# A change to a kernel

A Trainium2 kernel in Tile. Each change is traced through the code before it is run; then its result is given, and at the end why.

## The reference

~~~python
import numpy as np
import jax
import jax.numpy as jnp
def _softmax(x, axis=-1):
    return jax.nn.softmax(x, axis=axis)
def _gelu(x):
    return jax.nn.gelu(x, approximate=True)
def _silu(x):
    return jax.nn.silu(x)
def _sigmoid(x):
    return jax.nn.sigmoid(x)
def _layernorm(x, axis=-1, eps=1e-05):
    m = jnp.mean(x, axis=axis, keepdims=True)
    v = jnp.var(x, axis=axis, keepdims=True)
    return (x - m) / jnp.sqrt(v + eps)
def _scatter_add(tgt, idx, src, axis=0):
    return tgt.at[idx].add(src)
def _segment_sum(src, seg, n):
    return jax.ops.segment_sum(src, seg, n)
kernel_name = 'mk_sandwich_d1_jaxref_r4_343e3b'
def setup_inputs(seed: int=0):
    np.random.seed(seed)
    _w = jnp.asarray
    def _L0_attn_setup():
        import jax, jax.numpy as jnp
        import numpy as np
        H = 16
        G = 4
        THETA = 10000.0
        def _rope(x, cos, sin):
            x0 = x[..., ::2]
            x1 = x[..., 1::2]
            r0 = x0 * cos - x1 * sin
            r1 = x0 * sin + x1 * cos
            return jnp.stack([r0, r1], axis=-1).reshape(x.shape)
        key = jax.random.key(seed)
        ks = jax.random.split(key, 5)
        B, S, D = (2, 512, 256)
        return {'x': jax.random.normal(ks[0], (B, S, D), jnp.float32), 'Wq': jax.random.normal(ks[1], (D, D), jnp.float32) * 0.02, 'Wk': jax.random.normal(ks[2], (D, D // G), jnp.float32) * 0.02, 'Wv': jax.random.normal(ks[3], (D, D // G), jnp.float32) * 0.02, 'Wo': jax.random.normal(ks[4], (D, D), jnp.float32) * 0.02}
    _L0_attn_in = _L0_attn_setup()
    def _L0_ffn_setup():
        import jax, jax.numpy as jnp
        import numpy as np
        THRESH_FACTOR = 0.7
        def ternary_quantize(w):
            delta = THRESH_FACTOR * jnp.mean(jnp.abs(w))
            return jnp.where(w > delta, 1.0, jnp.where(w < -delta, -1.0, 0.0)).astype(w.dtype)
        key = jax.random.key(seed)
        k1, k2, k3 = jax.random.split(key, 3)
        B, S, D_IN, D_OUT = (8, 1024, 256, 256)
        inp = {'input': jax.random.normal(k1, (B, S, D_IN), dtype=jnp.float32), 'weight': jax.random.normal(k2, (D_OUT, D_IN), dtype=jnp.float32) * (1.0 / np.sqrt(D_IN)), 'alpha': jnp.ones((1,), dtype=jnp.float32), 'bias': jax.random.normal(k3, (D_OUT,), dtype=jnp.float32) * (1.0 / np.sqrt(D_IN))}
        return inp
    _L0_ffn_in = _L0_ffn_setup()
    _d = {'L0_attn_x': _L0_attn_in['x'], 'L0_attn_Wq': _L0_attn_in['Wq'], 'L0_attn_Wk': _L0_attn_in['Wk'], 'L0_attn_Wv': _L0_attn_in['Wv'], 'L0_attn_Wo': _L0_attn_in['Wo'], 'L0_ffn_weight': _L0_ffn_in['weight'], 'L0_ffn_alpha': _L0_ffn_in['alpha'], 'L0_ffn_bias': _L0_ffn_in['bias']}
    _x0 = _d['L0_attn_x']
    _d['L0_attn_x'] = jax.random.normal(jax.random.fold_in(jax.random.key(seed), 1), (8, 1024, 256), dtype=_x0.dtype)
    del _x0
    return _d
def reference(L0_attn_x, L0_attn_Wq, L0_attn_Wk, L0_attn_Wv, L0_attn_Wo, L0_ffn_weight, L0_ffn_alpha, L0_ffn_bias):
    def _L0_attn_ref(x, Wq, Wk, Wv, Wo):
        import jax, jax.numpy as jnp
        import numpy as np
        H = 16
        G = 4
        THETA = 10000.0
        def _rope(x, cos, sin):
            x0 = x[..., ::2]
            x1 = x[..., 1::2]
            r0 = x0 * cos - x1 * sin
            r1 = x0 * sin + x1 * cos
            return jnp.stack([r0, r1], axis=-1).reshape(x.shape)
        B, S, D = x.shape
        hd = D // H
        Hkv = H // G
        q = x @ Wq
        k = x @ Wk
        v = x @ Wv
        k = jnp.repeat(k.reshape(B, S, Hkv, hd), G, axis=2)
        v = jnp.repeat(v.reshape(B, S, Hkv, hd), G, axis=2)
        inv = 1.0 / THETA ** (jnp.arange(0, D, 2, dtype=jnp.float32) / D)
        ang = jnp.arange(S, dtype=jnp.float32)[:, None] * inv[None, :]
        q = _rope(q, jnp.cos(ang)[None], jnp.sin(ang)[None])
        angk = ang[:, :hd // 2]
        k = _rope(k, jnp.cos(angk)[None, :, None, :], jnp.sin(angk)[None, :, None, :])
        q = q.reshape(B, S, H, hd).transpose(0, 2, 1, 3)
        k = k.transpose(0, 2, 1, 3)
        v = v.transpose(0, 2, 1, 3)
        scores = jnp.einsum('bhqd,bhkd->bhqk', q, k) / jnp.sqrt(jnp.float32(D))
        p = jax.nn.softmax(scores, axis=-1)
        o = jnp.einsum('bhqk,bhkd->bhqd', p, v)
        o = o.transpose(0, 2, 1, 3).reshape(B, S, D)
        return o @ Wo
    def _L0_ffn_ref(input, weight, alpha, bias):
        import jax, jax.numpy as jnp
        import numpy as np
        THRESH_FACTOR = 0.7
        def ternary_quantize(w):
            delta = THRESH_FACTOR * jnp.mean(jnp.abs(w))
            return jnp.where(w > delta, 1.0, jnp.where(w < -delta, -1.0, 0.0)).astype(w.dtype)
        w_ternary = ternary_quantize(weight)
        w_eff = w_ternary * alpha
        out = jnp.einsum('bsd,od->bso', input, w_eff) + bias
        return out
    x = L0_attn_x
    x = x + _layernorm(_L0_attn_ref(_layernorm(x, axis=-1), L0_attn_Wq, L0_attn_Wk, L0_attn_Wv, L0_attn_Wo), axis=-1)
    x = x + _layernorm(_L0_ffn_ref(_layernorm(x, axis=-1), L0_ffn_weight, L0_ffn_alpha, L0_ffn_bias), axis=-1)
    return x
_drawn_inputs = setup_inputs
def setup_inputs(seed=0):
    import zlib
    import numpy as np
    out = dict(_drawn_inputs(seed))
    spreads = {}
    factors = {'L0_attn_Wq': 3.738, 'L0_attn_Wk': 3.697, 'L0_ffn_bias': 8.0}
    for name, (base, spread) in spreads.items():
        noise = np.random.default_rng([zlib.crc32(name.encode()), seed]).standard_normal(out[name].shape)
        drawn = base * np.exp(spread * noise) if base else spread * noise
        out[name] = jnp.asarray(drawn.astype(out[name].dtype))
    for name, factor in factors.items():
        out[name] = (out[name] * factor).astype(out[name].dtype)
    return out
~~~

## The kernel

This version passes the check below.

~~~python
from contextlib import ExitStack
import concourse.bass as bass
import concourse.tile as tile
from concourse import mybir
from concourse.masks import make_identity
from concourse._compat import with_exitstack
F32 = mybir.dt.float32
F32R = mybir.dt.float32r
AF = mybir.ActivationFunctionType
ALU = mybir.AluOpType
AX = mybir.AxisListType
PSUM = bass.MemoryType.PSUM
DRAM = bass.MemoryType.DRAM
P = 128
H = 16
HKV = 4
G = H // HKV
HD = 16
UT = 4
UQ = UT * P
EPS = 1e-5
THRESH_FACTOR = 0.7
@with_exitstack
def kernel_body(
    ctx: ExitStack,
    tc: tile.TileContext,
    x: bass.AP,
    w_q: bass.AP,
    w_k: bass.AP,
    w_v: bass.AP,
    w_o: bass.AP,
    ffn_w: bass.AP,
    alpha: bass.AP,
    bias: bass.AP,
    cos: bass.AP,
    sin: bass.AP,
    out: bass.AP,
):
    nc = tc.nc
    B, S, D = x.shape
    DK = HKV * HD
    ROT = D + DK
    QKV = ROT + DK
    ND = D // P
    NK = S // P
    UPB = S // UQ
    NU = B * UPB
    const = ctx.enter_context(tc.tile_pool(name="const", bufs=1))
    xp = ctx.enter_context(tc.tile_pool(name="xp", bufs=2))
    small = ctx.enter_context(tc.tile_pool(name="small", bufs=4))
    work = ctx.enter_context(tc.tile_pool(name="work", bufs=2))
    qkp = ctx.enter_context(tc.tile_pool(name="qkp", bufs=1))
    qsp = ctx.enter_context(tc.tile_pool(name="qsp", bufs=2))
    ep = ctx.enter_context(tc.tile_pool(name="ep", bufs=5))
    avp = ctx.enter_context(tc.tile_pool(name="avp", bufs=6))
    tailp = ctx.enter_context(tc.tile_pool(name="tailp", bufs=1))
    dram = ctx.enter_context(tc.tile_pool(name="dram", bufs=3, space=DRAM))
    ps_sc = ctx.enter_context(tc.tile_pool(name="ps_sc", bufs=3, space=PSUM))
    ps_av = ctx.enter_context(tc.tile_pool(name="ps_av", bufs=1, space=PSUM))
    ps_m = ctx.enter_context(tc.tile_pool(name="ps_m", bufs=1, space=PSUM))
    def load_x(u, tag, bufs):
        b, half = divmod(u, UPB)
        t = xp.tile([P, UT, D], F32, tag=tag, name=f"{tag}_{u}", bufs=bufs)
        nc.sync.dma_start(
            out=t, in_=x[b, half * UQ : (half + 1) * UQ, :].rearrange("(t p) d -> p t d", p=P)
        )
        return t
    x_sb = {0: load_x(0, "x", 2)}
    ident = const.tile([P, P], F32, name="ident")
    make_identity(nc, ident)
    ident_r = const.tile([P, P], F32R, name="ident_r")
    nc.vector.tensor_copy(ident_r, ident)
    wqkv = const.tile([P, ND, QKV], F32, name="wqkv")
    for src, lo, n in ((w_q, 0, D), (w_k, D, DK), (w_v, ROT, DK)):
        nc.scalar.dma_start(
            out=wqkv[:, :, lo : lo + n], in_=src.rearrange("(c p) n -> p c n", p=P)
        )
    cos_sb = const.tile([P, NK, ROT // 2], F32, name="cos_sb")
    sin_sb = const.tile([P, NK, ROT], F32, name="sin_sb")
    for half in range(UPB):
        ts = slice(half * UT, (half + 1) * UT)
        nc.sync.dma_start(out=cos_sb[:, ts, :], in_=cos[:, ts, :])
        nc.sync.dma_start(out=sin_sb[:, ts, :], in_=sin[:, ts, :])
        if half == 0:
            x_sb[1] = load_x(1, "x", 2)
    wo_sb = const.tile([P, ND, D], F32, name="wo_sb")
    nc.scalar.dma_start(out=wo_sb, in_=w_o.rearrange("(c p) n -> p c n", p=P))
    bias_bc = const.tile([P, D], F32, name="bias_bc")
    nc.scalar.dma_start(out=bias_bc, in_=bias.partition_broadcast(P))
    alpha_bc = const.tile([P, 1], F32, name="alpha_bc")
    nc.scalar.dma_start(out=alpha_bc, in_=alpha.partition_broadcast(P))
    mhalf = const.tile([P, UT], F32, name="mhalf")
    nc.gpsimd.memset(mhalf, -0.5)
    k_st, v_aug = [], []
    for i in range(3):
        k_st.append(const.tile([P, 2, S], F32R, name=f"k_st{i}"))
        v_aug.append(const.tile([P, NK, HKV, 32], F32, name=f"v_aug{i}"))
    def fill_constant_parts(i):
        for a in range(2):
            nc.gpsimd.memset(k_st[i][64 * a + 32 : 64 * a + 64].bitcast(F32), -1.0)
        nc.gpsimd.memset(v_aug[i], 1.0)
    spare = [True]
    def psum(shape, name, dtype=F32):
        if spare[0]:
            return ps_sc.tile(shape, dtype, tag="sc", name=name)
        return ps_m.tile(shape, dtype, tag="m", name=name)
    wt = const.tile([P, ND, D], F32R, name="wt")
    def prepare_ffn_weight():
        ones = work.tile([P, P], F32, tag="xn", name="ones")
        nc.gpsimd.memset(ones, 1.0)
        fw = tailp.tile([P, ND, D], F32, tag="a", name="fw")
        nc.scalar.dma_start(out=fw, in_=ffn_w.rearrange("(c p) d -> p c d", p=P))
        part = small.tile([P, 1], F32, tag="part", name="part")
        nc.vector.tensor_reduce(part, fw, AX.XY, ALU.add, apply_absolute_value=True)
        tot = psum([P, 1], "tot")
        nc.tensor.matmul(tot, ones, part, start=True, stop=True)
        delta = small.tile([P, 2], F32, tag="delta", name="delta")
        nc.vector.tensor_scalar(
            delta[:, 0:1], tot, 1.0 / (D * D), THRESH_FACTOR, ALU.mult, ALU.mult
        )
        nc.vector.tensor_scalar(delta[:, 1:2], delta[:, 0:1], -1.0, None, ALU.mult)
        up = tailp.tile([P, ND, D], F32, tag="xn2", name="up")
        down = tailp.tile([P, ND, D], F32, tag="x1", name="down")
        nc.vector.tensor_scalar(up, fw, delta[:, 0:1], None, ALU.is_gt)
        nc.vector.tensor_scalar(down, fw, delta[:, 1:2], None, ALU.is_lt)
        nc.vector.tensor_tensor(up, up, down, ALU.subtract)
        pt = psum([P, ND, D], "pt_w")
        for oc in range(ND):
            for dc in range(ND):
                nc.tensor.transpose(
                    pt[:, dc, oc * P : (oc + 1) * P], up[:, oc, dc * P : (dc + 1) * P], ident
                )
        nc.vector.tensor_copy(wt, pt)
    def ln_stats(mv, src, t):
        st = small.tile([P, 6], F32, tag="bnst", name="bnst")
        nc.vector.bn_stats(st, src)
        nc.vector.bn_aggr(mv[:, t, :], st)
    def ln_scales(mv):
        sc = small.tile([P, 2, UT], F32, tag="lnsc", name="lnsc")
        nc.gpsimd.tensor_scalar(sc[:, 0, :], mv[:, :, 0], -1.0, 0.0, ALU.mult, ALU.add)
        ve = small.tile([P, UT], F32, tag="lnve", name="lnve")
        nc.gpsimd.tensor_scalar(ve, mv[:, :, 1], EPS, 1.0, ALU.add, ALU.mult)
        nc.gpsimd.tensor_tensor(sc[:, 1, :], ve, mhalf, ALU.pow)
        return sc
    def ln_apply(dst, src, sc, t):
        nc.gpsimd.tensor_scalar(
            dst, src, sc[:, 0, t : t + 1], sc[:, 1, t : t + 1], ALU.add, ALU.mult
        )
    def new_mv(name):
        return small.tile([P, UT, 2], F32, tag="mv", name=name)
    def transposed(src, tag, name, split=False):
        pt = psum([P, 2, ND, P], f"pt_{name}")
        for t in range(2):
            for c in range(ND):
                nc.tensor.transpose(pt[:, t, c, :], src[:, t, c * P : (c + 1) * P], ident)
        if not split:
            dst = work.tile([P, 2, ND, P], F32, tag=tag, name=name)
            nc.scalar.copy(dst, pt)
            return dst
        hi = work.tile([P, 2, ND, P], F32R, tag=tag + "h", name=name + "h")
        lo = work.tile([P, 2, ND, P], F32R, tag=tag + "l", name=name + "l")
        nc.scalar.copy(hi, pt)
        nc.vector.tensor_tensor(lo, pt, hi.bitcast(F32), ALU.subtract)
        return hi, lo
    q_st, dq = {}, {}
    class Project:
        def __init__(self, u):
            self.u = u
            self.b, self.half = divmod(u, UPB)
            self.xt = {}
            mv = new_mv(f"mv0_{u}")
            for t in range(UT):
                ln_stats(mv, x_sb[u][:, t, :], t)
            self.sc = ln_scales(mv)
            self.rot = qkp.tile([P, UT, ROT], F32, tag="rot", name=f"rot_{u}")
            self.hi = qkp.tile([P, 3, UQ], F32R, tag="hi", name=f"hi_{u}")
            self.lo = qkp.tile([P, 3, UQ], F32R, tag="lo", name=f"lo_{u}")
        def x(self, p):
            u = self.u
            xn = work.tile([P, 2, D], F32, tag="xn", name=f"xn_{u}_{p}")
            for t in range(2):
                ln_apply(xn[:, t, :], x_sb[u][:, 2 * p + t, :], self.sc, 2 * p + t)
            self.xt[p] = transposed(xn, "xt", f"xt_{u}_{p}")
        def p(self, t):
            u, ts, xt = self.u, self.half * UT + t, self.xt[t // 2]
            pq = psum([P, QKV], f"pq_{u}_{t}")
            for c in range(ND):
                nc.tensor.matmul(
                    pq, xt[:, t % 2, c, :], wqkv[:, c, :], start=(c == 0), stop=(c == ND - 1)
                )
            t1 = work.tile([P, ROT], F32, tag="t1", name=f"t1_{u}_{t}")
            t2 = work.tile([P, ROT], F32, tag="t2", name=f"t2_{u}_{t}")
            nc.vector.tensor_tensor(
                t1.rearrange("p (i e) -> p i e", e=2),
                pq[:, :ROT].rearrange("p (i e) -> p i e", e=2),
                cos_sb[:, ts, :].unsqueeze(2).to_broadcast([P, ROT // 2, 2]),
                ALU.mult,
            )
            nc.vector.tensor_tensor(
                t2[:, 0::2], pq[:, 1:ROT:2], sin_sb[:, ts, 0::2], ALU.mult
            )
            nc.vector.tensor_tensor(
                t2[:, 1::2], pq[:, 0:ROT:2], sin_sb[:, ts, 1::2], ALU.mult
            )
            nc.scalar.copy(
                v_aug[self.b % 3][:, ts, :, 0:HD],
                pq[:, ROT:].rearrange("p (r d) -> p r d", d=HD),
            )
            nc.gpsimd.tensor_tensor(self.rot[:, t, :], t1, t2, ALU.add)
        def q(self, p):
            u = self.u
            tok = slice(2 * p * P, 2 * (p + 1) * P)
            pt = psum([P, ND, 2, P], f"ptq_{u}_{p}")
            for c in range(ND):
                for t in range(2):
                    nc.tensor.transpose(
                        pt[:, c, t, :], self.rot[:, 2 * p + t, c * P : (c + 1) * P], ident
                    )
            qt = work.tile([P, ND, 2 * P], F32, tag="qt", name=f"qt_{u}_{p}")
            nc.scalar.copy(qt, pt.rearrange("p c t k -> p c (t k)"))
            hi, lo = self.hi[:, 0:ND, tok], self.lo[:, 0:ND, tok]
            nc.gpsimd.tensor_scalar(hi, qt, 1.0, 0.0, ALU.mult, ALU.add)
            nc.gpsimd.tensor_tensor(lo, qt, hi.bitcast(F32), ALU.subtract)
        def k(self):
            u = self.u
            pt = psum([DK, UQ], f"ptk_{u}")
            for t in range(UT):
                nc.tensor.transpose(pt[:, t * P : (t + 1) * P], self.rot[:, t, D:ROT], ident)
            qt = work.tile([P, UQ], F32, tag="qt", name=f"kt_{u}")
            nc.scalar.copy(qt[:DK], pt)
            hi, lo = self.hi[:DK, ND, :], self.lo[:DK, ND, :]
            nc.gpsimd.tensor_scalar(hi, qt[:DK], 1.0, 0.0, ALU.mult, ALU.add)
            nc.gpsimd.tensor_tensor(lo, qt[:DK], hi.bitcast(F32), ALU.subtract)
            dk, dq[u] = [], []
            for i, part in enumerate((self.hi, self.lo)):
                dk.append(dram.tile([DK, UQ], F32, tag=f"dk{i}", name=f"dk{i}_{u}"))
                nc.sync.dma_start(out=dk[i], in_=part[0:DK, ND, :].bitcast(F32))
                dq[u].append(dram.tile([P, ND, UQ], F32, tag=f"dq{i}", name=f"dq{i}_{u}"))
                nc.sync.dma_start(out=dq[u][i], in_=part[:, 0:ND, :].bitcast(F32))
            keys = slice(self.half * UQ, (self.half + 1) * UQ)
            for band, i in enumerate((0, 1, 0)):
                for a in range(2):
                    rows = slice(64 * a + HD * band, 64 * a + HD * band + HD)
                    nc.sync.dma_start(
                        out=k_st[self.b % 3][rows, :, keys].bitcast(F32),
                        in_=dk[i].rearrange("(r a d) t -> a d r t", a=2, d=HD)[a],
                    )
    def stack_queries(u):
        q_st[u] = qsp.tile([P, G, 2, UQ], F32R, tag="qs", name=f"qs_{u}")
        for band, i in enumerate((0, 0, 1)):
            for a in range(2):
                rows = slice(64 * a + HD * band, 64 * a + HD * band + HD)
                nc.sync.dma_start(
                    out=q_st[u][rows].bitcast(F32),
                    in_=dq[u][i][64 * a : 64 * a + 64].rearrange("(j d) c t -> d j c t", d=HD),
                )
    mx = {}
    NROW = 3 * HD
    def max_half(n, r2):
        i, m = divmod(n, NK)
        u, j = divmod(i, G)
        ch, t = divmod(m, UT)
        ks = k_st[(u // UPB) % 3]
        if m == 0 and r2 == 0:
            mx[i] = small.tile([P, 2, UT, 2, 2], F32, tag="mx", name=f"mx_{i}")
        sc = ps_sc.tile([P, 2, 512], F32, tag="sc", name=f"sm_{i}_{m}_{r2}")
        for a in range(2):
            rows = slice(64 * a, 64 * a + NROW)
            nc.tensor.matmul(
                sc[:, a, :],
                q_st[u][rows, j, r2, t * P : (t + 1) * P],
                ks[rows, r2, ch * 512 : (ch + 1) * 512],
                start=True,
                stop=True,
            )
        nc.vector.tensor_reduce(mx[i][:, ch, t, :, r2], sc, AX.X, ALU.max)
    mhl = {}
    def shift_split(i):
        m = mx.pop(i)
        mc = small.tile([P, UT, 2, 2], F32, tag="mc", name=f"mc_{i}")
        nc.vector.tensor_tensor(mc, m[:, 0], m[:, 1], ALU.max)
        hl = mhl[i] = small.tile([P, UT, 2, 2, 2], F32R, tag="mhl", name=f"mhl_{i}")
        nc.vector.tensor_copy(hl[:, :, :, 0, :], mc)
        nc.vector.tensor_tensor(
            hl[:, :, :, 1, :], mc, hl[:, :, :, 0, :].bitcast(F32), ALU.subtract
        )
    def shift_rows(i):
        u, j = divmod(i, G)
        hl = mhl.pop(i)
        pm = psum([8, UQ], f"pm_{i}", F32R)
        for t in range(UT):
            nc.tensor.transpose(
                pm[:, t * P : (t + 1) * P],
                hl[:, t].rearrange("p a l r -> p (a l r)"),
                ident_r,
            )
        mh = work.tile([8, UQ], F32, tag="mh", name=f"mh_{i}")
        nc.scalar.copy(mh, pm.bitcast(F32))
        for a in range(2):
            for l in range(2):
                row, src = 64 * a + NROW + l, 4 * a + 2 * l
                nc.sync.dma_start(
                    out=q_st[u][row : row + 1, j, :, :].bitcast(F32), in_=mh[src : src + 2, :]
                )
    es, av_ps, av_sb = {}, {}, {}
    def exp_half(n, r2):
        i, kt = divmod(n, NK)
        u, j = divmod(i, G)
        ks = k_st[(u // UPB) % 3]
        sc = ps_sc.tile([P, 2, 512], F32, tag="sc", name=f"se_{i}_{kt}_{r2}")
        for a in range(2):
            rows = slice(64 * a, 64 * a + NROW + 2)
            nc.tensor.matmul(
                sc[:, a, :],
                ks[rows, r2, kt * P : (kt + 1) * P],
                q_st[u][rows, j, r2, :],
                start=True,
                stop=True,
            )
        e = es[n, r2] = ep.tile([P, 2, 512], F32, tag="e", name=f"e_{i}_{kt}_{r2}")
        nc.scalar.activation(e, sc, AF.Exp, scale=1.0 / D**0.5)
    def av_step(n):
        i, kt = divmod(n, NK)
        u, j = divmod(i, G)
        va = v_aug[(u // UPB) % 3]
        if kt == 0:
            av_ps[0] = ps_av.tile([P, UQ], F32, tag="av", name=f"av_{i}")
        e = [es.pop((n, r2)) for r2 in range(2)]
        for r in (1, 2, 3, 0):
            nc.tensor.matmul(
                av_ps[0][32 * r : 32 * r + 32, :],
                va[:, kt, r, :],
                e[r // 2][:, r % 2, :],
                start=(kt == 0),
                stop=(kt == NK - 1),
            )
        if kt == NK - 1:
            a = avp.tile([P, UQ], F32, tag="avsb", name=f"avsb_{i}")
            nc.scalar.copy(a, av_ps[0])
            av_sb[u, j] = a
    class Tail:
        def __init__(self, u):
            self.u = u
            self.xr = load_x(u, "xr", 1)
            self.a = tailp.tile([P, UT, D], F32, tag="a", name=f"a_{u}")
            self.mv = new_mv(f"mv1_{u}")
            self.on, self.ot, self.xs = {}, {}, {}
        def n(self, t):
            u = self.u
            pt = psum([P, G, HKV, 32], f"po_{u}_{t}")
            for j in range(G):
                nc.tensor.transpose(
                    pt[:, j].rearrange("p r d -> p (r d)"),
                    av_sb[u, j][:, t * P : (t + 1) * P],
                    ident,
                )
            rec = small.tile([P, G, HKV], F32, tag="rec", name=f"rec_{u}_{t}")
            nc.vector.reciprocal(rec, pt[:, :, :, HD])
            if t % 2 == 0:
                self.on[t // 2] = work.tile([P, 2, D], F32, tag="on", name=f"on_{u}_{t}")
            nc.vector.tensor_tensor(
                self.on[t // 2][:, t % 2, :].rearrange("p (r j d) -> p j r d", r=HKV, d=HD),
                pt[:, :, :, 0:HD],
                rec.unsqueeze(3).to_broadcast([P, G, HKV, HD]),
                ALU.mult,
            )
        def o(self, p):
            self.ot[p] = transposed(self.on[p], "ot", f"ot_{self.u}_{p}")
        def w(self, p):
            pa = psum([P, 2, D], f"pa_{self.u}_{p}")
            for t in range(2):
                for c in range(ND):
                    nc.tensor.matmul(
                        pa[:, t, :],
                        self.ot[p][:, t, c, :],
                        wo_sb[:, c, :],
                        start=(c == 0),
                        stop=(c == ND - 1),
                    )
            nc.scalar.copy(self.a[:, 2 * p : 2 * p + 2, :], pa)
            for t in range(2 * p, 2 * p + 2):
                ln_stats(self.mv, self.a[:, t, :], t)
            if p == 1:
                self.middle()
        def middle(self):
            u, a = self.u, self.a
            sc = ln_scales(self.mv)
            x1 = self.x1 = tailp.tile([P, UT, D], F32, tag="x1", name=f"x1_{u}")
            mv = new_mv(f"mv2_{u}")
            for t in range(UT):
                ln_apply(a[:, t, :], a[:, t, :], sc, t)
                nc.gpsimd.tensor_tensor(x1[:, t, :], a[:, t, :], self.xr[:, t, :], ALU.add)
                ln_stats(mv, x1[:, t, :], t)
            sc = ln_scales(mv)
            self.xn2 = tailp.tile([P, UT, D], F32, tag="xn2", name=f"xn2_{u}")
            for t in range(UT):
                ln_apply(self.xn2[:, t, :], x1[:, t, :], sc, t)
            self.ff = tailp.tile([P, UT, D], F32, tag="a", name=f"f_{u}")
            self.mv = new_mv(f"mv3_{u}")
        def x(self, p):
            self.xs[p] = transposed(
                self.xn2[:, 2 * p : 2 * p + 2, :], "xt2", f"xt2_{self.u}_{p}", split=True
            )
        def f(self, p):
            pf = psum([P, 2, D], f"pf_{self.u}_{p}")
            for t in range(2):
                for i in range(2 * ND):
                    nc.tensor.matmul(
                        pf[:, t, :],
                        self.xs[p][i // ND][:, t, i % ND, :],
                        wt[:, i % ND, :],
                        start=(i == 0),
                        stop=(i == 2 * ND - 1),
                    )
            f = self.ff[:, 2 * p : 2 * p + 2, :]
            nc.vector.scalar_tensor_tensor(
                f, pf, alpha_bc, bias_bc.unsqueeze(1).to_broadcast([P, 2, D]), ALU.mult, ALU.add
            )
            for t in range(2 * p, 2 * p + 2):
                ln_stats(self.mv, self.ff[:, t, :], t)
            if p == 1:
                self.end()
        def end(self):
            b, half = divmod(self.u, UPB)
            sc = ln_scales(self.mv)
            for t in range(UT):
                ln_apply(self.ff[:, t, :], self.ff[:, t, :], sc, t)
                nc.gpsimd.tensor_tensor(
                    self.x1[:, t, :], self.x1[:, t, :], self.ff[:, t, :], ALU.add
                )
            nc.sync.dma_start(
                out=out[b, half * UQ : (half + 1) * UQ, :].rearrange("(t p) d -> p t d", p=P),
                in_=self.x1,
            )
    LEAD = 12
    SPU = G * NK
    NSTEP = NU * SPU
    todo = {}
    def at(step, f, *args):
        todo.setdefault(max(step, -LEAD), []).append((f, args))
    projects, tails = {}, {}
    def begin_project(u):
        projects[u] = Project(u)
    def begin_tail(u):
        tails[u] = Tail(u)
    def part(of, u, name, *args):
        getattr(of[u], name)(*args)
    def load(u):
        x_sb[u] = load_x(u, "x", 2)
    P_PARTS = (("x", 0), ("x", 1), ("p", 0), ("p", 1), ("q", 0), ("p", 2), ("p", 3), ("q", 1), ("k",))
    T_PARTS = (
        (0, "n", 0), (2, "n", 1), (3, "o", 0), (5, "n", 2), (6, "w", 0), (8, "n", 3),
        (9, "o", 1), (11, "w", 1), (18, "x", 0), (20, "x", 1), (22, "f", 0), (24, "f", 1),
    )
    for u in range(2, NU):
        start = SPU * u - LEAD - 4 - 2 * SPU
        at(start - 8, load, u)
        at(start - 1, begin_project, u)
        for k, (name, *args) in enumerate(P_PARTS):
            at(start + 1 + (k * SPU) // len(P_PARTS), part, projects, u, name, *args)
        at(SPU * (u - 1) + 1, stack_queries, u)
    for u in range(NU - 1):
        start = SPU * (u + 1) + 2
        at(start - 1, begin_tail, u)
        for k, name, *args in T_PARTS:
            at(start + k, part, tails, u, name, *args)
    with tc.manual_schedule(engines={mybir.EngineType.PE}):
        begin_project(0)
        fill_constant_parts(0)
        begin_project(1)
        for u in range(2):
            for name, *args in P_PARTS:
                part(projects, u, name, *args)
            stack_queries(u)
        prepare_ffn_weight()
        fill_constant_parts(1)
        fill_constant_parts(2)
        spare[0] = False
        for n in range(-LEAD, NSTEP + 1):
            for r2 in range(2):
                if 0 <= n < NSTEP:
                    exp_half(n, r2)
                if n + LEAD < NSTEP:
                    max_half(n + LEAD, r2)
                if r2 == 0 and n > 0:
                    av_step(n - 1)
            if n + LEAD < NSTEP and (n + LEAD) % NK == NK - 1:
                shift_split((n + LEAD) // NK)
            if NK <= n + LEAD <= NSTEP and (n + LEAD) % NK == 0:
                shift_rows((n + LEAD) // NK - 1)
            for f, args in todo.pop(n, ()):
                f(*args)
        spare[0] = True
        begin_tail(NU - 1)
        for _, name, *args in T_PARTS:
            part(tails, NU - 1, name, *args)
def _tables(S, D, DK):
    import numpy as np
    inv = np.float32(1.0) / np.float32(10000.0) ** (
        np.arange(0, D, 2, dtype=np.float32) / np.float32(D)
    )
    ang = np.arange(S, dtype=np.float32)[:, None] * inv[None, :]
    ang = np.concatenate([ang] + [ang[:, : HD // 2]] * (DK // HD), axis=1)
    c, s = np.cos(ang), np.sin(ang)
    sin = np.stack([-s, s], axis=-1).reshape(S, D + DK)
    return [
        np.ascontiguousarray(a.reshape(S // P, P, -1).transpose(1, 0, 2)).astype(np.float32)
        for a in (c, sin)
    ]
_INS = [
    "L0_attn_x",
    "L0_attn_Wq",
    "L0_attn_Wk",
    "L0_attn_Wv",
    "L0_attn_Wo",
    "L0_ffn_weight",
    "L0_ffn_alpha",
    "L0_ffn_bias",
]
def kernel(**inputs):
    import numpy as np
    import concourse.bacc as bacc
    from concourse.bass_utils import run_bass_kernel_spmd
    nc = bacc.Bacc("TRN2", target_bir_lowering=False, num_devices=1)
    given = {name: np.ascontiguousarray(inputs[name]) for name in _INS}
    shape = given["L0_attn_x"].shape
    cos, sin = _tables(shape[1], shape[2], given["L0_attn_Wk"].shape[1])
    given["rope_cos"], given["rope_sin"] = cos, sin
    arrays, args = {}, []
    for name, a in given.items():
        arrays[f"in_{name}"] = a
        args.append(
            nc.dram_tensor(
                f"in_{name}", a.shape, mybir.dt.from_np(a.dtype), kind="ExternalInput"
            ).ap()
        )
    args.append(nc.dram_tensor("out_x", shape, F32, kind="ExternalOutput").ap())
    with tile.TileContext(nc, schedule_with_timeline_sim=True) as tc:
        kernel_body(tc, *args)
    r = run_bass_kernel_spmd(nc, [arrays], core_ids=[0])
    return r.results[0]["out_x"]
~~~

## The check

Each version is built for the chip and then run in the instruction-level simulator with its race detector on. The run must end, and the outputs must be finite and agree with the reference within bounds. A version can fail by a data race, a semaphore race, a deadlock, NaN or inf, wrong values, a read of memory that it has not written, or a refusal by the build. The simulator fills memory that was never written with NaN and refuses most reads of bytes that still belong to an earlier tile. Tile gives a tile its slot at its first write; tiles of one tag take their slots in the order in which the code first writes them, while other ready work may be reordered; a deadlock over slots is found when the kernel is built.

## Change 1, to the kernel above

~~~diff
--- before.py
+++ after.py
@@ -50,14 +50,13 @@
     small = ctx.enter_context(tc.tile_pool(name="small", bufs=4))
     work = ctx.enter_context(tc.tile_pool(name="work", bufs=2))
     qkp = ctx.enter_context(tc.tile_pool(name="qkp", bufs=1))
-    qsp = ctx.enter_context(tc.tile_pool(name="qsp", bufs=2))
-    ep = ctx.enter_context(tc.tile_pool(name="ep", bufs=5))
-    avp = ctx.enter_context(tc.tile_pool(name="avp", bufs=6))
+    ep = ctx.enter_context(tc.tile_pool(name="ep", bufs=4))
+    avp = ctx.enter_context(tc.tile_pool(name="avp", bufs=5))
     tailp = ctx.enter_context(tc.tile_pool(name="tailp", bufs=1))
     dram = ctx.enter_context(tc.tile_pool(name="dram", bufs=3, space=DRAM))
-    ps_sc = ctx.enter_context(tc.tile_pool(name="ps_sc", bufs=3, space=PSUM))
+    ps_mx = ctx.enter_context(tc.tile_pool(name="ps_mx", bufs=2, space=PSUM))
+    ps_e = ctx.enter_context(tc.tile_pool(name="ps_e", bufs=3, space=PSUM))
     ps_av = ctx.enter_context(tc.tile_pool(name="ps_av", bufs=1, space=PSUM))
-    ps_m = ctx.enter_context(tc.tile_pool(name="ps_m", bufs=1, space=PSUM))
     def load_x(u, tag, bufs):
         b, half = divmod(u, UPB)
         t = xp.tile([P, UT, D], F32, tag=tag, name=f"{tag}_{u}", bufs=bufs)
@@ -91,7 +90,11 @@
     nc.scalar.dma_start(out=alpha_bc, in_=alpha.partition_broadcast(P))
     mhalf = const.tile([P, UT], F32, name="mhalf")
     nc.gpsimd.memset(mhalf, -0.5)
-    k_st, v_aug = [], []
+    k_st, v_aug, q_st = [], [], []
+    for i in range(2):
+        q_st.append(const.tile([P, G, 2, UQ], F32R, name=f"q_st{i}"))
+        for a in range(2):
+            nc.vector.memset(q_st[i][64 * a + 32 : 64 * a + 64].bitcast(F32), 0.0)
     for i in range(3):
         k_st.append(const.tile([P, 2, S], F32R, name=f"k_st{i}"))
         v_aug.append(const.tile([P, NK, HKV, 32], F32, name=f"v_aug{i}"))
@@ -99,11 +102,13 @@
         for a in range(2):
             nc.gpsimd.memset(k_st[i][64 * a + 32 : 64 * a + 64].bitcast(F32), -1.0)
         nc.gpsimd.memset(v_aug[i], 1.0)
-    spare = [True]
+    spare = [1]
     def psum(shape, name, dtype=F32):
         if spare[0]:
-            return ps_sc.tile(shape, dtype, tag="sc", name=name)
-        return ps_m.tile(shape, dtype, tag="m", name=name)
+            spare[0] += 1
+            if spare[0] % 5 < 2:
+                return ps_mx.tile(shape, dtype, tag="sm", name=name)
+        return ps_e.tile(shape, dtype, tag="se", name=name)
     wt = const.tile([P, ND, D], F32R, name="wt")
     def prepare_ffn_weight():
         ones = work.tile([P, P], F32, tag="xn", name="ones")
@@ -148,21 +153,22 @@
         )
     def new_mv(name):
         return small.tile([P, UT, 2], F32, tag="mv", name=name)
-    def transposed(src, tag, name, split=False):
-        pt = psum([P, 2, ND, P], f"pt_{name}")
+    def transposed(src, tag, name):
+        pt = psum([P, 2, ND, P], f"pt_{name}", src.dtype)
         for t in range(2):
             for c in range(ND):
-                nc.tensor.transpose(pt[:, t, c, :], src[:, t, c * P : (c + 1) * P], ident)
-        if not split:
-            dst = work.tile([P, 2, ND, P], F32, tag=tag, name=name)
-            nc.scalar.copy(dst, pt)
-            return dst
-        hi = work.tile([P, 2, ND, P], F32R, tag=tag + "h", name=name + "h")
-        lo = work.tile([P, 2, ND, P], F32R, tag=tag + "l", name=name + "l")
-        nc.scalar.copy(hi, pt)
-        nc.vector.tensor_tensor(lo, pt, hi.bitcast(F32), ALU.subtract)
-        return hi, lo
-    q_st, dq = {}, {}
+                nc.tensor.transpose(
+                    pt[:, t, c, :],
+                    src[:, t, c * P : (c + 1) * P],
+                    ident if src.dtype == F32 else ident_r,
+                )
+        dst = work.tile([P, 2, ND, P], src.dtype, tag=tag, name=name)
+        nc.scalar.copy(dst, pt if src.dtype == F32 else pt.bitcast(F32))
+        return dst
+    def split(hi, lo, src):
+        nc.gpsimd.tensor_scalar(hi, src, 1.0, 0.0, ALU.mult, ALU.add)
+        nc.gpsimd.tensor_tensor(lo, src, hi.bitcast(F32), ALU.subtract)
+    dq = {}
     class Project:
         def __init__(self, u):
             self.u = u
@@ -171,16 +177,15 @@
             mv = new_mv(f"mv0_{u}")
             for t in range(UT):
                 ln_stats(mv, x_sb[u][:, t, :], t)
-            self.sc = ln_scales(mv)
+            sc = ln_scales(mv)
+            self.xn = qkp.tile([P, UT, D], F32, tag="xn", name=f"xn_{u}")
+            for t in range(UT):
+                ln_apply(self.xn[:, t, :], x_sb[u][:, t, :], sc, t)
             self.rot = qkp.tile([P, UT, ROT], F32, tag="rot", name=f"rot_{u}")
             self.hi = qkp.tile([P, 3, UQ], F32R, tag="hi", name=f"hi_{u}")
             self.lo = qkp.tile([P, 3, UQ], F32R, tag="lo", name=f"lo_{u}")
         def x(self, p):
-            u = self.u
-            xn = work.tile([P, 2, D], F32, tag="xn", name=f"xn_{u}_{p}")
-            for t in range(2):
-                ln_apply(xn[:, t, :], x_sb[u][:, 2 * p + t, :], self.sc, 2 * p + t)
-            self.xt[p] = transposed(xn, "xt", f"xt_{u}_{p}")
+            self.xt[p] = transposed(self.xn[:, 2 * p : 2 * p + 2, :], "xt", f"xt_{self.u}_{p}")
         def p(self, t):
             u, ts, xt = self.u, self.half * UT + t, self.xt[t // 2]
             pq = psum([P, QKV], f"pq_{u}_{t}")
@@ -188,25 +193,23 @@
                 nc.tensor.matmul(
                     pq, xt[:, t % 2, c, :], wqkv[:, c, :], start=(c == 0), stop=(c == ND - 1)
                 )
-            t1 = work.tile([P, ROT], F32, tag="t1", name=f"t1_{u}_{t}")
-            t2 = work.tile([P, ROT], F32, tag="t2", name=f"t2_{u}_{t}")
-            nc.vector.tensor_tensor(
-                t1.rearrange("p (i e) -> p i e", e=2),
-                pq[:, :ROT].rearrange("p (i e) -> p i e", e=2),
-                cos_sb[:, ts, :].unsqueeze(2).to_broadcast([P, ROT // 2, 2]),
-                ALU.mult,
-            )
-            nc.vector.tensor_tensor(
-                t2[:, 0::2], pq[:, 1:ROT:2], sin_sb[:, ts, 0::2], ALU.mult
-            )
-            nc.vector.tensor_tensor(
-                t2[:, 1::2], pq[:, 0:ROT:2], sin_sb[:, ts, 1::2], ALU.mult
-            )
             nc.scalar.copy(
                 v_aug[self.b % 3][:, ts, :, 0:HD],
                 pq[:, ROT:].rearrange("p (r d) -> p r d", d=HD),
             )
-            nc.gpsimd.tensor_tensor(self.rot[:, t, :], t1, t2, ALU.add)
+            qk = work.tile([P, ROT], F32, tag="qk", name=f"qk_{u}_{t}")
+            nc.scalar.copy(qk, pq[:, :ROT])
+            rot = self.rot[:, t, :]
+            nc.gpsimd.tensor_tensor(
+                rot.rearrange("p (i e) -> p i e", e=2),
+                qk.rearrange("p (i e) -> p i e", e=2),
+                cos_sb[:, ts, :].unsqueeze(2).to_broadcast([P, ROT // 2, 2]),
+                ALU.mult,
+            )
+            t2 = work.tile([P, ROT], F32, tag="t2", name=f"t2_{u}_{t}")
+            nc.gpsimd.tensor_tensor(t2[:, 0::2], qk[:, 1::2], sin_sb[:, ts, 0::2], ALU.mult)
+            nc.gpsimd.tensor_tensor(t2[:, 1::2], qk[:, 0::2], sin_sb[:, ts, 1::2], ALU.mult)
+            nc.gpsimd.tensor_tensor(rot, rot, t2, ALU.add)
         def q(self, p):
             u = self.u
             tok = slice(2 * p * P, 2 * (p + 1) * P)
@@ -218,9 +221,7 @@
                     )
             qt = work.tile([P, ND, 2 * P], F32, tag="qt", name=f"qt_{u}_{p}")
             nc.scalar.copy(qt, pt.rearrange("p c t k -> p c (t k)"))
-            hi, lo = self.hi[:, 0:ND, tok], self.lo[:, 0:ND, tok]
-            nc.gpsimd.tensor_scalar(hi, qt, 1.0, 0.0, ALU.mult, ALU.add)
-            nc.gpsimd.tensor_tensor(lo, qt, hi.bitcast(F32), ALU.subtract)
+            split(self.hi[:, 0:ND, tok], self.lo[:, 0:ND, tok], qt)
         def k(self):
             u = self.u
             pt = psum([DK, UQ], f"ptk_{u}")
@@ -228,9 +229,7 @@
                 nc.tensor.transpose(pt[:, t * P : (t + 1) * P], self.rot[:, t, D:ROT], ident)
             qt = work.tile([P, UQ], F32, tag="qt", name=f"kt_{u}")
             nc.scalar.copy(qt[:DK], pt)
-            hi, lo = self.hi[:DK, ND, :], self.lo[:DK, ND, :]
-            nc.gpsimd.tensor_scalar(hi, qt[:DK], 1.0, 0.0, ALU.mult, ALU.add)
-            nc.gpsimd.tensor_tensor(lo, qt[:DK], hi.bitcast(F32), ALU.subtract)
+            split(self.hi[:DK, ND, :], self.lo[:DK, ND, :], qt[:DK])
             dk, dq[u] = [], []
             for i, part in enumerate((self.hi, self.lo)):
                 dk.append(dram.tile([DK, UQ], F32, tag=f"dk{i}", name=f"dk{i}_{u}"))
@@ -246,12 +245,11 @@
                         in_=dk[i].rearrange("(r a d) t -> a d r t", a=2, d=HD)[a],
                     )
     def stack_queries(u):
-        q_st[u] = qsp.tile([P, G, 2, UQ], F32R, tag="qs", name=f"qs_{u}")
         for band, i in enumerate((0, 0, 1)):
             for a in range(2):
                 rows = slice(64 * a + HD * band, 64 * a + HD * band + HD)
                 nc.sync.dma_start(
-                    out=q_st[u][rows].bitcast(F32),
+                    out=q_st[u % 2][rows].bitcast(F32),
                     in_=dq[u][i][64 * a : 64 * a + 64].rearrange("(j d) c t -> d j c t", d=HD),
                 )
     mx = {}
@@ -263,12 +261,12 @@
         ks = k_st[(u // UPB) % 3]
         if m == 0 and r2 == 0:
             mx[i] = small.tile([P, 2, UT, 2, 2], F32, tag="mx", name=f"mx_{i}")
-        sc = ps_sc.tile([P, 2, 512], F32, tag="sc", name=f"sm_{i}_{m}_{r2}")
+        sc = ps_mx.tile([P, 2, 512], F32, tag="sm", name=f"sm_{i}_{m}_{r2}")
         for a in range(2):
             rows = slice(64 * a, 64 * a + NROW)
             nc.tensor.matmul(
                 sc[:, a, :],
-                q_st[u][rows, j, r2, t * P : (t + 1) * P],
+                q_st[u % 2][rows, j, r2, t * P : (t + 1) * P],
                 ks[rows, r2, ch * 512 : (ch + 1) * 512],
                 start=True,
                 stop=True,
@@ -300,25 +298,25 @@
             for l in range(2):
                 row, src = 64 * a + NROW + l, 4 * a + 2 * l
                 nc.sync.dma_start(
-                    out=q_st[u][row : row + 1, j, :, :].bitcast(F32), in_=mh[src : src + 2, :]
+                    out=q_st[u % 2][row : row + 1, j, :, :].bitcast(F32), in_=mh[src : src + 2, :]
                 )
     es, av_ps, av_sb = {}, {}, {}
     def exp_half(n, r2):
         i, kt = divmod(n, NK)
         u, j = divmod(i, G)
         ks = k_st[(u // UPB) % 3]
-        sc = ps_sc.tile([P, 2, 512], F32, tag="sc", name=f"se_{i}_{kt}_{r2}")
+        e = es[n, r2] = ep.tile([P, 2, 512], F32, tag="e", name=f"e_{i}_{kt}_{r2}")
         for a in range(2):
-            rows = slice(64 * a, 64 * a + NROW + 2)
+            rows = slice(64 * a, 64 * a + 64)
+            sc = ps_e.tile([P, 512], F32, tag="se", name=f"se_{i}_{kt}_{r2}_{a}")
             nc.tensor.matmul(
-                sc[:, a, :],
+                sc,
                 ks[rows, r2, kt * P : (kt + 1) * P],
-                q_st[u][rows, j, r2, :],
+                q_st[u % 2][rows, j, r2, :],
                 start=True,
                 stop=True,
             )
-        e = es[n, r2] = ep.tile([P, 2, 512], F32, tag="e", name=f"e_{i}_{kt}_{r2}")
-        nc.scalar.activation(e, sc, AF.Exp, scale=1.0 / D**0.5)
+            nc.scalar.activation(e[:, a, :], sc, AF.Exp, scale=1.0 / D**0.5)
     def av_step(n):
         i, kt = divmod(n, NK)
         u, j = divmod(i, G)
@@ -392,29 +390,34 @@
                 nc.gpsimd.tensor_tensor(x1[:, t, :], a[:, t, :], self.xr[:, t, :], ALU.add)
                 ln_stats(mv, x1[:, t, :], t)
             sc = ln_scales(mv)
-            self.xn2 = tailp.tile([P, UT, D], F32, tag="xn2", name=f"xn2_{u}")
+            xn = tailp.tile([P, UT, D], F32, tag="xn2", name=f"xn2_{u}")
+            self.hi = tailp.tile([P, UT, D], F32R, tag="xh2", name=f"xh2_{u}")
+            self.lo = tailp.tile([P, UT, D], F32R, tag="xl2", name=f"xl2_{u}")
             for t in range(UT):
-                ln_apply(self.xn2[:, t, :], x1[:, t, :], sc, t)
+                ln_apply(xn[:, t, :], x1[:, t, :], sc, t)
+                if t % 2:
+                    ts = slice(t - 1, t + 1)
+                    split(self.hi[:, ts, :], self.lo[:, ts, :], xn[:, ts, :])
             self.ff = tailp.tile([P, UT, D], F32, tag="a", name=f"f_{u}")
             self.mv = new_mv(f"mv3_{u}")
-        def x(self, p):
-            self.xs[p] = transposed(
-                self.xn2[:, 2 * p : 2 * p + 2, :], "xt2", f"xt2_{self.u}_{p}", split=True
-            )
+        def x(self, p, l):
+            src = (self.hi, self.lo)[l][:, 2 * p : 2 * p + 2, :]
+            self.xs[p, l] = transposed(src, f"xt2{l}", f"xt2{l}_{self.u}_{p}")
         def f(self, p):
             pf = psum([P, 2, D], f"pf_{self.u}_{p}")
             for t in range(2):
                 for i in range(2 * ND):
                     nc.tensor.matmul(
                         pf[:, t, :],
-                        self.xs[p][i // ND][:, t, i % ND, :],
+                        self.xs[p, i // ND][:, t, i % ND, :],
                         wt[:, i % ND, :],
                         start=(i == 0),
                         stop=(i == 2 * ND - 1),
                     )
             f = self.ff[:, 2 * p : 2 * p + 2, :]
-            nc.vector.scalar_tensor_tensor(
-                f, pf, alpha_bc, bias_bc.unsqueeze(1).to_broadcast([P, 2, D]), ALU.mult, ALU.add
+            nc.scalar.activation(f, pf, AF.Identity, scale=alpha_bc)
+            nc.gpsimd.tensor_tensor(
+                f, f, bias_bc.unsqueeze(1).to_broadcast([P, 2, D]), ALU.add
             )
             for t in range(2 * p, 2 * p + 2):
                 ln_stats(self.mv, self.ff[:, t, :], t)
@@ -449,13 +452,14 @@
         x_sb[u] = load_x(u, "x", 2)
     P_PARTS = (("x", 0), ("x", 1), ("p", 0), ("p", 1), ("q", 0), ("p", 2), ("p", 3), ("q", 1), ("k",))
     T_PARTS = (
-        (0, "n", 0), (2, "n", 1), (3, "o", 0), (5, "n", 2), (6, "w", 0), (8, "n", 3),
-        (9, "o", 1), (11, "w", 1), (18, "x", 0), (20, "x", 1), (22, "f", 0), (24, "f", 1),
+        (0, "n", 0), (1, "n", 1), (2, "o", 0), (3, "n", 2), (4, "w", 0), (5, "n", 3),
+        (6, "o", 1), (8, "w", 1), (16, "x", 0, 0), (18, "x", 0, 1), (19, "x", 1, 0),
+        (20, "x", 1, 1), (22, "f", 0), (24, "f", 1),
     )
     for u in range(2, NU):
         start = SPU * u - LEAD - 4 - 2 * SPU
-        at(start - 8, load, u)
-        at(start - 1, begin_project, u)
+        at(start - 16, load, u)
+        at(start - 6, begin_project, u)
         for k, (name, *args) in enumerate(P_PARTS):
             at(start + 1 + (k * SPU) // len(P_PARTS), part, projects, u, name, *args)
         at(SPU * (u - 1) + 1, stack_queries, u)
@@ -475,7 +479,7 @@
         prepare_ffn_weight()
         fill_constant_parts(1)
         fill_constant_parts(2)
-        spare[0] = False
+        spare[0] = 0
         for n in range(-LEAD, NSTEP + 1):
             for r2 in range(2):
                 if 0 <= n < NSTEP:
@@ -490,7 +494,8 @@
                 shift_rows((n + LEAD) // NK - 1)
             for f, args in todo.pop(n, ()):
                 f(*args)
-        spare[0] = True
+        assert not todo, todo
+        spare[0] = 1
         begin_tail(NU - 1)
         for _, name, *args in T_PARTS:
             part(tails, NU - 1, name, *args)
~~~

### Trace

1. The diff, in order.
- Pools: `qsp` and `ps_m` go, `ep` 5→4, `avp` 6→5, and `ps_sc` becomes `ps_mx` (2) plus `ps_e` (3).
- `q_st` becomes two const tiles with rows 32:64 and 96:128 zeroed.
- `psum` rotates between tags `sm` and `se` while `spare` is nonzero.
- `transposed` follows `src.dtype`. `split` moves to GpSimd.
- Project normalizes in `__init__` into `qkp` tag `xn`, one buffer.
- Rope moves to ScalarE and GpSimd.
- Queries are indexed `u % 2`. `exp_half` uses 64 rows and one tile per `a`.
- The tail splits before transposing. `f` uses `AF.Identity` and a GpSimd add.
- The step tables shift, and an assert is added.

2. PSUM space. `sm` is 2×512×4 = 4096 bytes, two banks, times 2 = 4 banks. For `se`, `[P, 512]` is 2048; `[P,2,ND,P]`, `[P,ND,2,P]`, `[P,2,D]` and `[P,G,HKV,32]` are all 2048; `[P,QKV]` is 1536. One bank times 3 = 3. `av` takes 1. The total is exactly 8.

3. SBUF in bytes per partition.
- Old const tiles: 512+512+3072+5120+10240+2048+1024+32+32+24576+12288+2048 = 61504.
- `q_st`: 2×16384 = 32768, giving 94272.
- `xp`: 3×4096 gives 106560.
- `small`: (32×6+128+64+128+64)×4 = 2304 gives 108864.
- `work`: `xn` 512, `qk` and `t2` 2560, and seven tags of 2048 (`xt qt mh on ot xt20 xt21`) make 17408, doubled 34816, giving 143680.
- `qkp`: 4096+5120+6144+6144 = 21504 gives 165184.
- `ep`: 16384 gives 181568. `avp`: 10240 gives 191808.
- `tailp`: 5×4096 = 20480 gives 212288.

The Trainium skill's SBUF page puts usable space near 208 KiB, 212992 bytes. That leaves a few hundred bytes: tight, but under.

4. Does one-buffer `xn` deadlock in the prologue? `begin_project(0)` writes xn_0, and `begin_project(1)` writes xn_1 before any `x` part of unit 0 is traced. xn_1's first write needs the transposes of `x(0)` and `x(1)` of unit 0. On PE these come first; they need xn_0, `ident`, PSUM slots and ScalarE copies into `xt` (two slots). None needs xn_1 or a GpSimd instruction placed after it: `fill_constant_parts(0)` precedes it. So even a GpSimd queue held at xn_1 is freed by PE. `rot`, `hi` and `lo` get first writes only in later parts. No cycle.

5. Later trips. For u=2, start = 64−12−4−64 = −16; load, begin, x0 (−15) and x1 (−12) all land at −12, appended in that order. For u=3, start=16: load at 0, begin at 10, x0 at 17. For general u, begin is at start−6, and the previous x1 was at start−32+4. The previous `k` is at start−3, after begin, but begin writes only `xn`, whose readers are done. `x` slots: load(u) at start−16 follows begin(u−1) at start−38.

6. `assert not todo`. The latest tail is NU−2=14: start 482, last part 506, under 512. The last stack is 32×14+1 = 449. The clamp holds the low end at −12. The dict empties.

7. Query buffers reused without pool releases. `stack_queries(u)` runs at 32(u−1)+1; the last exp of u−2 is at 32(u−1)−1. For u=2 that is step 33 against 31. The first max reader of u is at 32u−12. The accesses overlap on one tile in correct program order, so Tile draws WAR and RAW edges. `shift_rows(i)` is at 8i−4, before exp at 8i.

8. Are all 64 rows in exp written and neutral? Bands fill 0:16, 16:32, 32:48 and 64:112; shift fills 48, 49, 112 and 113. Rows 50:64 and 114:128 of `q_st` hold 0.0 from `nc.vector.memset`, and `k_st` there holds −1.0. The product is 0. Nothing later writes those rows, so the wider contraction changes no value. The rows start at 0 and 64, legal row positions.

9. Exp slots. Order in step n: exp(n,0), max, av(n−1), exp(n,1). Live e tiles: (n−1,0), (n−1,1), (n,0) make three, and (n,1) is written only after av(n−1) has read the first two; (n,0) reuses a slot freed by av(n−2) in step n−1. Each `sc` is read by ScalarE alone, and that reader depends on no later PE instruction. Three `se` slots shared with `psum` therefore drain.

10. `avsb`, five slots. Unit u's four are written by 32(u+1); (u+1,0) at +8 takes the fifth; (u+1,1) at +16 needs (u,0), last read by `n(3)` at 32(u+1)+7. Free in time.

11. New tail order: n0, n1, o0, n2, w0, n3, o1 at 0 to 6, w1 at 8. Each `o` follows both of its `n` parts. `x` at 16 follows `middle`, which writes `hi` and `lo` in pairs at odd t. f(0) at 22 finds xs[0,0] and xs[0,1]; `xt20` and `xt21` have two buffers each, enough for p=0 and 1.

12. Dtypes. `hi` and `lo` are F32R, transposed with `ident_r` into an F32R PSUM tile and copied from `pt.bitcast(F32)` to F32R, the same forms as `shift_rows` plus a rounding output. `hi` and `lo` are already rounded, so the copy preserves them. Float32 sources keep `ident`.

13. Rope. `qk` holds pq[:, :320]. `rot` = qk×cos, t2 even = qk odd × sin even, t2 odd = qk even × sin odd, and the sum is as before. All GpSimd operands are SBUF, which meets the PSUM page's ban on GpSimd PSUM access. Each element is combined on its own partition.

14. `f`: ScalarE gives pf×alpha with `scale=alpha_bc`, a [P,1] operand the ScalarE page allows; GpSimd then adds the bias from SBUF, and stats read `ff` afterwards. Tag `a` goes a_u → ff_u → a_{u+1}, with releases in that order.

15. Rotation: counters 2, 3, 4 use `se`, 5, 6 use `sm`, and so on. All smaller tiles fit in `sm`. Tiles of each tag drain by copies; `tot` and `pt_w` are read by Vector directly. At `spare[0] = 0` the choice is `se` only.

16. Weighing. No ordering, coverage or value fault appears. The riskiest new access is the 64-row read of `q_st`, closed by the memset of `q_st[i][64 * a + 32 : 64 * a + 64]`. The remaining doubt is the margin of a few hundred bytes in SBUF, and then the early write of xn_1, which step 4 closes. The forecast is a pass.

Verdict before the run: it passes the check (chance of passing: 84 in 100).

### Result

The version passed the check.

## Why change 1 passed

A near version produced NaN or inf:

~~~text
output 0 (8, 1024, 256): relative error nan (under 2e-2 is asked for); farthest at (7, 0, 0): nan for 2.1900999546051025; 131072 of 2097152 elements are not finite
~~~

From that version to this one:

~~~diff
--- before.py
+++ after.py
@@ -453,7 +453,7 @@
     P_PARTS = (("x", 0), ("x", 1), ("p", 0), ("p", 1), ("q", 0), ("p", 2), ("p", 3), ("q", 1), ("k",))
     T_PARTS = (
-        (0, "n", 0), (2, "n", 1), (3, "o", 0), (5, "n", 2), (6, "w", 0), (8, "n", 3),
-        (9, "o", 1), (11, "w", 1), (20, "x", 0, 0), (22, "x", 0, 1), (24, "x", 1, 0),
-        (26, "x", 1, 1), (28, "f", 0), (31, "f", 1),
+        (0, "n", 0), (1, "n", 1), (2, "o", 0), (3, "n", 2), (4, "w", 0), (5, "n", 3),
+        (6, "o", 1), (8, "w", 1), (16, "x", 0, 0), (18, "x", 0, 1), (19, "x", 1, 0),
+        (20, "x", 1, 1), (22, "f", 0), (24, "f", 1),
     )
     for u in range(2, NU):
@@ -495,4 +495,5 @@
             for f, args in todo.pop(n, ()):
                 f(*args)
+        assert not todo, todo
         spare[0] = 1
         begin_tail(NU - 1)
~~~

The place most easily broken is a part queued for a step that the main loop never reaches. The loop is `for n in range(-LEAD, NSTEP + 1)`, so with `NSTEP` = 16 × 32 = 512 the last step is 512. The last tail placed by `at` is unit 14, with `start = SPU * (u + 1) + 2` = 482. The entry `(24, "f", 1)` puts its final part at 506, and `f(1)` calls `end()`, which holds the only store of that unit to `out`. `assert not todo, todo` would stop the build if any entry were left over.

The near version had `(31, "f", 1)`, which gives 513, one step past the loop, and no assert. Its `(28, "f", 0)` at 510 still ran. `end()` never ran for unit 14, which is `divmod(14, UPB)` = batch 7, half 0: 512 × 256 = 131072 elements. The message reports exactly 131072 non-finite elements and the farthest at (7, 0, 0). They are NaN because the simulator fills unwritten memory with NaN. Unit 15 was safe, since its tail runs after the loop. Unit 13's last part fell at 481.

The deciding rule comes from the code: every queued step must be at most `NSTEP`. The message confirms it.

The trace in hindsight. Step 6 decided it: 482 + 24 = 506, within a loop ending at 512, so "The dict empties". It is the place where the near version broke, though step 16 ranked the 64-row read of `q_st` as riskiest.

Step 5 is false at "begin writes only `xn`": `begin_project` also writes the `small` tiles `bnst`, `mv`, `lnsc` and `lnve`. Step 15 is false at "Tiles of each tag drain by copies", with only `tot` and `pt_w` excepted: the `po` tiles are read by `reciprocal` and `tensor_tensor`, and `pf` by an `AF.Identity` activation. Neither changes the outcome.

The byte total of step 3 recounts to 212288, and the build accepted it. The pass also settles the early write of `xn_1` for the build and the simulator; a chip run is not run.

To carry over. When offsets in a table of deferred steps change, add the largest offset to the last unit's start and compare it with the loop's final step, especially when the last part holds the output store.
